# A change to a kernel

A Trainium2 kernel in raw Bass. Each change is traced through the code before it is run; then its result is given, and at the end why.

## The inputs

From the reference program:

~~~python
kernel_name = 'mk_metaformer_d1_conv_nchw256_r4_d8863b'
~~~

The reference program's inputs, by name, type and shape:

~~~text
x: float32 [16, 64, 56, 56]
L0_conv_weight: float32 [64, 64, 3, 3]
L0_conv_bias: float32 [64]
L0_ffn_W_gat: float32 [64, 16]
L0_ffn_att_src: float32 [4, 4]
L0_ffn_att_dst: float32 [4, 4]
L0_ffn_b_gat: float32 [16]
L0_ffn_ln_gamma: float32 [16]
L0_ffn_ln_beta: float32 [16]
L0_ffn_W1: float32 [4, 64, 128]
L0_ffn_b1: float32 [4, 128]
L0_ffn_W2: float32 [4, 128, 64]
L0_ffn_b2: float32 [4, 64]
L0_ffn_edge_index: int32 [2, 262144]
~~~

## The kernel

This version passes the check below. Parts that the changes do not touch are left out, as marked.

~~~python
from contextlib import ExitStack, contextmanager
import concourse.bass as bass
from concourse import mybir
F32 = mybir.dt.float32
BF16 = mybir.dt.bfloat16
F16 = mybir.dt.float16
I32 = mybir.dt.int32
U32 = mybir.dt.uint32
U16 = mybir.dt.uint16
ALU = mybir.AluOpType
ACT = mybir.ActivationFunctionType
AX = mybir.AxisListType
P = 128
B, CH, HGT, WID = 16, 64, 56, 56
# ... lines 15 to 20 left out
M = B * HGT * WID
TOK = 112
TOK_TILES = HALF // TOK
GROUP = 36
FLAT = B * CH * HGT * WID
GROUPS_P = -(-FLAT // (GROUP * P))
QCHUNKS = 17
QGROUPS = GROUPS_P // QCHUNKS
FLAT_P = GROUPS_P * GROUP
assert QCHUNKS * QGROUPS == GROUPS_P
# ... lines 31 to 35 left out
ECOLS = EDGES // P
HEADS, DIM = 4, 4
FEAT = HEADS * DIM
ROW = FEAT + 2 * HEADS
VALS = FEAT + HEADS
# ... lines 41 to 44 left out
NQ = M // P
SORT_TILES = 64
SG = ECOLS // SORT_TILES
# ... lines 48 to 53 left out
U = 4
UNIT_RUN_BITS = 7
UG = 4
G = UG * U
# ... lines 58 to 64 stand in the diff
ALL_PLACES = PLACES + SG * RUN_COLS
assert 1 << RUN_BITS == RUN and 1 << UNIT_RUN_BITS == U * P // RUN == P
BLKS = NB + 1
EXPERTS, HID = 4, 128
# ... lines 69 to 77 left out
def link(eng, instr, sig):
    instr.then_inc(sig.sem, 1)
    sig.k += 1
    eng.wait_ge(sig.sem, sig.value)
def hold(eng, sem, value, turns):
    eng.wait_ge(sem, value)
    eng.sem_inc(turns, 1)
@contextmanager
def rolled(eng, start, stop, sig, per_trip):
    first = sig.value
    with eng.Fori(start, stop) as i:
        sig.base, sig.k = (i - start) * per_trip + first, 0
        yield i
        assert sig.k == per_trip, sig.k
    sig.base, sig.k = first + (stop - start) * per_trip, 0
def build(nc, x, conv_w, conv_b, w_gat, att_src, att_dst, b_gat, ln_g, ln_b, w1, b1, w2, b2, edges, out):
    ctx = ExitStack()
    with ctx:
        def sb(name, shape, dt=F32):
            return ctx.enter_context(nc.sbuf_tensor(name, shape, dt))
        def sems(names):
            return {n: ctx.enter_context(nc.semaphore(n)) for n in names.split()}
# ... lines 100 to 103 left out
        x1_d = dram("x1_d", [B * CHUNKS, P, CHUNK])
        t_d = dram("t_d", [B * CHUNKS, P, CHUNK])
        mlp_d = dram("mlp_d", [B * CHUNKS, 2, P, 2, CHUNK])
        node_d = dram("node_d", [M, ROW])
        edge_d = dram("edge_d", [P * ALL_PLACES, RUN * FIELDS], F16)
        blk_d = dram("blk_d", [P * ID_W], I32)
        gate_d = dram("gate_d", [NQ // GQ, GQ, 3 * EXPERTS, P], BF16)
# ... lines 111 to 119 left out
        eps_t = sb("eps_t", [P, 1])
        scratch_i = sb("scratch_i", [P, P], I32)
        cbias = sb("cbias", [P, 1])
        proj = sb("proj", [P, 2, ROW])
        att = sb("att", [P, 2, FEAT])
        attw = sb("attw", [P, FEAT])
        vecs = sb("vecs", [P, 3, FEAT])
# ... lines 127 to 134 left out
        with ExitStack() as ph:
            def tb(name, shape, dt=F32):
                return ph.enter_context(nc.sbuf_tensor(name, shape, dt))
# ... lines 138 to 143 left out
            X, D = [], []
# ... lines 145 to 149 left out
            dev = tb("dev", [TOK, TOK_TILES, 2])
# ... lines 151 to 214 left out
            def _(sp):
# ... lines 216 to 218 left out
                for h in range(2):
# ... lines 220 to 222 left out
                    sp.dma_start(proj[a:a + CH, h, 0:FEAT], w_gat).then_inc(s["weights_loaded"], 16)
                    sp.dma_start(w1s[a:a + CH], w1.rearrange("e d f -> d e f")).then_inc(s["weights_loaded"], 16)
                for k, v in enumerate((b_gat, ln_g, ln_b)):
                    sp.dma_start(vecs[:, k, :], v.rearrange("(k f) -> k f", k=1).broadcast_to([P, FEAT])).then_inc(s["weights_loaded"], 16)
                for k, v in enumerate((att_src, att_dst)):
                    sp.dma_start(att[:, k, :], v.rearrange("(k h) d -> k (h d)", k=1).broadcast_to([P, FEAT])).then_inc(s["weights_loaded"], 16)
# ... lines 229 to 234 left out
                def load_x(b, k):
                    for h in range(2):
                        sp.dma_start(X[k][h * CH:(h + 1) * CH].rearrange("p c n -> p (c n)"), pixels(x, b, h)).then_inc(s[f"x_loaded{k}"], 16)
# ... lines 238 to 251 left out
                for k in range(2):
                    sp.wait_ge(s[f"xn_stored{k}"], B // 2 * 32)
# ... lines 254 to 268 left out
                for k in range(2):
                    sp.wait_ge(s[f"q_stored{k}"], (QCHUNKS + 1 - k) // 2 * 16)
                def load_c(b, k):
                    for h in range(2):
# ... lines 273 to 275 left out
                        sp.dma_start(X[k][h * CH:(h + 1) * CH].rearrange("p c n -> p (c n)"), pixels(x, b, h)).then_inc(s[f"c_loaded{k}"], 16)
# ... lines 277 to 280 left out
                def store_pair(i, more):
                    for k in range(2):
                        b = i * 2 + k
                        hold(sp, s["summed"], b + 1, s["sp_turns"])
                        sp.dma_start(x1_d[bass.ds(b * CHUNKS, CHUNKS)].rearrange("c p n -> p c n"), X[k]).then_inc(s[f"x1_stored{k}"], 16)
# ... lines 286 to 288 left out
                        sp.dma_start(t_d[bass.ds(b * CHUNKS, CHUNKS)].rearrange("c p n -> p c n"), D[k]).then_inc(s[f"t_stored{k}"], 16)
# ... lines 290 to 299 left out
                for k in range(2):
                    sp.wait_ge(s[f"x1_stored{k}"], B // 2 * 16)
                    sp.wait_ge(s[f"t_stored{k}"], B // 2 * 16)
                sp.wait_ge(s["rows_stored"], B * 32)
                sp.wait_ge(s["blk_stored"], 16)
            @block.gpsimd
            def _(pool):
                step = Signal(s["pstep"])
# ... lines 308 to 354 left out
                for k in range(2):
                    pool.wait_ge(sent[k], SG // 2 * RUN_COLS * 16)
# ... lines 357 to 361 left out
            def variance_of(pe, k, done):
                squares = S[:].rearrange("p c n -> p (c n)")
                for j in range(TOK_TILES):
                    mm = pe.matmul(C[0:TOK, k, VAR_AT + j * 2:VAR_AT + (j + 1) * 2], squares[:, j * TOK:(j + 1) * TOK],
                                   halves[:].rearrange("p (h c) -> p h c", h=2)[:, :, 0], start=True, stop=True)
                mm.then_inc(done, 1)
# ... lines 368 to 374 left out
            def _(pe):
                pe.wait_ge(s["const_ready"], 1)
                pe.wait_ge(s["counted"], 1)
                n = NB * SG // 4
# ... lines 379 to 387 left out
                def sort_step(g, k, j):
                    if j == 0 and not (isinstance(g, int) and g < 2):
                        pe.wait_ge(s["group_out"], g - 1)
                    pe.wait_ge(s["spread_steps"], g * 2 + j + 1)
                    fields = wide_rec[:, j].rearrange("p v c t -> p (v c) t")
                    for t in range(STEP):
                        mm = pe.matmul(C[:, k, 0:FIELDS * SLOT_COLS], hot_lo[:, j, :, t], fields[:, :, t],
                                       start=(j == 0 and t == 0), stop=(j == 1 and t == STEP - 1))
                    mm.then_inc(s["step_sums"], 1)
                def norm_pair(i):
                    for k in range(2):
# ... lines 399 to 402 left out
                        mean_of(pe, X[k], s["mean_ready"])
                        pe.wait_ge(s["squared"], b + 1)
                        variance_of(pe, k, s["var_ready"])
# ... lines 406 to 408 left out
                with pe.Fori(1, B // 2) as i:
                    norm_pair(i)
                for k in range(2):
                    for j in range(2):
                        sort_step(k, k, j)
                with pe.Fori(1, SG // 4) as i:
# ... lines 415 to 420 stand in the diff
                        for t in range(TAPS):
                            r0 = c * CHUNK_ROWS + t // 3
                            mm = pe.matmul(A[:, c, 0:CHUNK], cw_t[:, t, :], Q[k][:, r0:r0 + CHUNK_ROWS, t % 3:t % 3 + WID],
                                           start=(t == 0), stop=(t == TAPS - 1))
                    mm.then_inc(s["conv_done"], 1)
                def project(b, k):
                    if not (isinstance(b, int) and b == 0):
                        pe.wait_ge(s["rows_ready"], b)
                    tokens = D[k].rearrange("p c n -> p (c n)")
                    for j in range(TOK_TILES):
                        mm = pe.matmul(C[0:TOK, 2 + j // 7, (j % 7) * 2 * ROW:(j % 7 + 1) * 2 * ROW],
                                       tokens[:, j * TOK:(j + 1) * TOK], proj[:].rearrange("p s f -> p (s f)"), start=True, stop=True)
# ... lines 433 to 452 stand in the diff
                    image_pair(i)
                image_pair(B // 2 - 1, True)
                project(B - 1, 1)
            @block.scalar
            def _(act):
# ... lines 458 to 460 left out
                def group_out(i, k):
                    act.wait_ge(s["step_sums"], i * 4 + k * 2 + 2)
                    if not (isinstance(i, int) and i == 0):
                        act.wait_ge(sent[k], i * (RUN_COLS * 16))
                    act.copy(run_slots[:, k].rearrange("p c v -> p v c"),
                             C[:, k, 0:FIELDS * SLOT_COLS].rearrange("p (v c) -> p v c", v=FIELDS)).then_inc(s["group_out"], 1)
                def deviations(eps, k, ready):
                    act.activation(dev[:].rearrange("p j h -> p (j h)"), C[0:TOK, k, VAR_AT:VAR_AT + 2 * TOK_TILES], ACT.Sqrt, bias=eps[0:TOK]).then_inc(ready, 1)
                with act.Fori(0, B // 2) as i:
                    for k in range(2):
# ... lines 471 to 473 left out
                        deviations(eps_c, k, s["deviated"])
                for k in range(2):
                    group_out(0, k)
# ... lines 477 to 488 stand in the diff
                        act.activation(S[:], D[k], ACT.Square).then_inc(s["squared2"], 1)
# ... lines 490 to 500 stand in the diff
                step = Signal(s["vstep"])
                def L(instr):
                    link(dve, instr, step)
                dve.wait_ge(s["edges_loaded"], 32)
                field_i = run[:].bitcast(I32)
                L(dve.tensor_scalar(field_i, dst[:], BLK_BITS, None, ALU.arith_shift_right))
                L(dve.tensor_copy(blk_h[:], field_i))
                by_group = mask_h[:].rearrange("p (g t) -> p g t", g=SG)
                for b in range(NB):
                    L(dve.tensor_scalar(mask_h[:], blk_h[:], float(b), None, ALU.is_equal))
                    for n in (SORT_TILES // 2, SORT_TILES // 4):
                        L(dve.tensor_tensor(by_group[:, :, 0:n], by_group[:, :, 0:n], by_group[:, :, n:2 * n], ALU.add))
                    L(dve.tensor_reduce(count[:, b, :], by_group[:, :, 0:SORT_TILES // 4], AX.X, ALU.add))
                dve.engine_nop().then_inc(s["counted"], 1)
                by_step = field_i.rearrange("p (n t) -> p n t", t=STEP)
                rest_i = pos[:].bitcast(I32)
# ... lines 517 to 522 left out
                L(dve.scalar_tensor_tensor(out=rec[:, :, 1, :], in0=by_step, scalar=float(P), in1=rest_i.rearrange("p (n t) -> p n t", t=STEP), op0=ALU.add, op1=ALU.add))
# ... lines 524 to 526 left out
                n = NB * SG // 4
                runs_i = field_i[:, 0:NB * SG]
                dve.wait_ge(s["const_ready"], 1)
                dve.wait_ge(s["prefix_ready"], 1)
                L(dve.tensor_scalar(banks(runs_i), C[:, :, 0:n], float(RUN - 1), None, ALU.add))
                L(dve.tensor_scalar(runs_i, runs_i, RUN_BITS, None, ALU.arith_shift_right))
                L(dve.tensor_copy(flat_runs, runs_i))
                L(dve.tensor_tensor_scan(flat_before, flat_runs, zeros_h[:], 0.0, ALU.add, ALU.add))
                L(dve.tensor_tensor(flat_before, flat_before, flat_runs, ALU.subtract))
                L(dve.tensor_reduce(start_b[:], runs, AX.X, ALU.add))
                L(dve.tensor_scalar(units_i[:], start_b[:], float(P - 1), None, ALU.add))
                L(dve.tensor_scalar(units_i[:], units_i[:], UNIT_RUN_BITS, None, ALU.arith_shift_right))
                L(dve.tensor_copy(units_b[:], units_i[:]))
                L(dve.tensor_tensor_scan(end_b[:], units_b[:], zero_row[:, 0:NB], 0.0, ALU.add, ALU.add))
                L(dve.tensor_tensor(start_b[:], end_b[:], units_b[:], ALU.subtract))
                L(dve.tensor_scalar(start_b[:], start_b[:], float(P), None, ALU.mult))
                L(dve.tensor_tensor(passed[:], end_b[:].rearrange("p (k n) -> p k n", k=1).broadcast_to([P, ID_W, NB]),
                                    unit_no[:].rearrange("p (n k) -> p n k", k=1).broadcast_to([P, ID_W, NB]), ALU.is_le))
                L(dve.tensor_reduce(unit_blk[:], passed[:], AX.X, ALU.add))
                L(dve.tensor_scalar(unit_blk_i[:], unit_blk[:], float(NB - 1), float(HI), ALU.min, ALU.mult))
                dve.engine_nop().then_inc(s["blocks_ready"], 1)
                L(dve.tensor_tensor(start_b[:], start_b[:], before[:, :, 0], ALU.subtract))
                L(dve.tensor_tensor(shift_g[:, :, 0:NB].rearrange("p g b -> p b g"), before,
                                    start_b[:].rearrange("p (b k) -> p b k", k=1).broadcast_to([P, NB, SG]), ALU.add))
                L(dve.tensor_scalar(shift_g[:, :, NB], lane[:, 0:SG], float(P * RUN_COLS), float(P * PLACES), ALU.mult, ALU.add))
                L(dve.tensor_copy(runs_g[:, :, 0:NB], runs.rearrange("p b g -> p g b")))
                L(dve.memset(runs_g[:, :, NB:BLKS], 0.0))
                L(dve.tensor_tensor_scan(local[:].rearrange("p g b -> p (g b)"), keep[:].rearrange("p g b -> p (g b)"),
                                         runs_g.rearrange("p g b -> p (g b)"), 0.0, ALU.mult, ALU.add))
# ... lines 556 to 559 left out
                L(dve.tensor_scalar(before, local[:, :, 0:NB].rearrange("p g b -> p b g"), float(RUN), -1.0, ALU.mult, ALU.add))
# ... lines 561 to 571 left out
                def one_hot_step(i, k, j):
                    g = i * 2 + k
                    if not (isinstance(g, int) and g == 0):
                        dve.wait_ge(s["step_sums"], g * 2 + j - 1)
                    cols = bass.ds((g * 2 + j) * STEP, STEP)
                    def over(v, n):
                        return v.rearrange("p (k t) -> p k t", k=1).broadcast_to([P, n, STEP])
                    L(dve.tensor_tensor(hot_lo[:, j], lane_h[:], over(slot_lo[:, cols], P), ALU.is_equal))
                    L(dve.tensor_tensor(hot_col, lane_h[:, 0:SLOT_COLS, :], over(slot_col[:, cols], SLOT_COLS), ALU.is_equal))
                def spread_step(i, k, j):
                    dve.tensor_tensor(wide_rec[:, j], hot_col.rearrange("p (k c) t -> p k c t", k=1).broadcast_to([P, FIELDS, SLOT_COLS, STEP]),
                                      rec[:, bass.ds(i * 4 + k * 2 + j, 1), :, :].rearrange("p k v t -> p v k t").broadcast_to([P, FIELDS, SLOT_COLS, STEP]),
                                      ALU.mult).then_inc(s["spread_steps"], 1)
                def group_places(i, k):
                    here = bass.ds(i * 2 + k, 1)
                    L(dve.tensor_tensor(reached[:], local[:, here, :].broadcast_to([P, RUN_COLS, BLKS]),
                                        run_no[:].rearrange("p (c k) -> p c k", k=1).broadcast_to([P, RUN_COLS, BLKS]), ALU.is_le))
                    L(dve.tensor_tensor(reached[:], reached[:], delta[:, here, :].broadcast_to([P, RUN_COLS, BLKS]), ALU.mult))
                    L(dve.tensor_reduce(place[:], reached[:], AX.X, ALU.add))
                    L(dve.tensor_tensor(place_i[:], place[:], run_no[:], ALU.add))
                    L(dve.tensor_scalar(place_p[:], place_i[:], P - 1, None, ALU.bitwise_and))
                    L(dve.tensor_scalar(place_i[:], place_i[:], LO_BITS, None, ALU.arith_shift_right))
                    if not (isinstance(i, int) and i == 0):
                        dve.wait_ge(sent[k], i * (RUN_COLS * 16))
                    dve.scalar_tensor_tensor(out=slots[:, k, :].bitcast(I32), in0=place_p[:], scalar=float(ALL_PLACES), in1=place_i[:],
                                             op0=ALU.mult, op1=ALU.add).then_inc(s["group_slots"], 1)
                SORT_LINKS = 2 * 2 + 6
                def quantise(vals, whole, quant, n):
# ... lines 600 to 605 left out
                    L(dve.tensor_scalar(ginv[:, 0:n], ginv[:, 0:n], 128.0, None, ALU.mult))
                    L(dve.tensor_scalar(gscale[:, 0:n], gscale[:, 0:n], 1.0 / 128.0, None, ALU.mult))
                    L(dve.tensor_tensor(vals, vals, wide(ginv[:, 0:n]), ALU.mult))
                    L(dve.tensor_scalar(vals, vals, MAGIC, MAGIC + 127.0, ALU.add, ALU.min))
                    L(dve.tensor_scalar(whole, vals, MAGIC - 128.0, MAGIC, ALU.max, ALU.subtract))
                    return dve.tensor_tensor(quant, whole, wide(gscale[:, 0:n]), ALU.mult)
# ... lines 612 to 620 left out
                for h in range(2):
                    a = slice(h * CH, (h + 1) * CH)
                    for k in range(2):
                        L(dve.tensor_tensor(attw[a, :], proj[a, h, 0:FEAT], att[a, k, :], ALU.mult))
                        L(dve.tensor_reduce(proj[a, h, FEAT + k * HEADS:FEAT + (k + 1) * HEADS],
                                            attw[a, :].rearrange("p (h d) -> p h d", h=HEADS), AX.X, ALU.add))
# ... lines 627 to 630 left out
                per_image = NB // B
                def scale(t, done):
                    flat, split = t.rearrange("p c n -> p (c n)"), 3 * 4 * TOK
                    L(dve.tensor_tensor(flat[:, 0:split].rearrange("p (k n) -> p k n", k=3), flat[:, 0:split].rearrange("p (k n) -> p k n", k=3),
                                        A[:, 0:3, 0:4 * TOK], ALU.mult))
                    dve.tensor_tensor(flat[:, split:HALF], flat[:, split:HALF], A[:, 3, 0:HALF - split], ALU.mult).then_inc(done, 1)
                def norm_pair(i):
                    for k in range(2):
# ... lines 639 to 642 left out
                        dve.tensor_tensor(D[k], X[k], A[:, :, 0:CHUNK], ALU.subtract).then_inc(s["centred"], 1)
                        rank(b * per_image)
                        dve.wait_ge(s["deviated"], b + 1)
                        dve.reciprocal(rstd[:], dev[:]).then_inc(s["rstd_ready"], 1)
# ... lines 647 to 652 left out
                with rolled(dve, 1, B // 2, step, 2 * (1 + per_image * 4)) as i:
                    norm_pair(i)
                for r in range(B * per_image, NB):
# ... lines 656 to 661 left out
                L(dve.tensor_scalar(slot_i, slot_i, RUN - 1, None, ALU.bitwise_and))
                L(dve.scalar_tensor_tensor(out=slot_col, in0=rest_i, scalar=float(RUN), in1=slot_i, op0=ALU.mult, op1=ALU.add))
                def quantise_chunk(i, k):
                    dve.wait_ge(s[f"f_loaded{k}"], i * 16 + 16)
# ... lines 666 to 704 stand in the diff
            nodes = tb("nodes", [P, NQ, ROW])
            acc = tb("acc", [P, NQ, VALS])
            srt = tb("srt", [P, TILES, FIELDS], F16)
            lo = srt[:, :, 2]
            hi = tb("hi", [P, TILES], BF16)
            src_no = tb("src_no", [P, TILES], I32)
            blk_row = tb("blk_row", [1, P * ID_W], I32)
            amax = tb("amax", [P, HEADS])
            amax_t = tb("amax_t", [HEADS, 1])
            amax_d = tb("amax_d", [HEADS, HEADS])
            na = tb("na", [P, NQ, HEADS])
            nb = tb("nb", [P, NQ, HEADS])
            lo_hot = tb("lo_hot", [P, UNROLL, G, P])
            hi_hot = tb("hi_hot", [P, UNROLL, G, HI])
            lo_hot_t = tb("lo_hot_t", [P, G, P])
            dst_rows = tb("dst_rows", [P, 2, UG, HI, HEADS])
            gath = tb("gath", [P, BUFS, G, ROW])
            places = tb("places", [P, BUFS, G], U32)
            picked = tb("picked", [P, G, HEADS, HI])
            adst = tb("adst", [P, G, HEADS])
            shift = tb("shift", [P, G, HEADS])
            logit = tb("logit", [P, G, HEADS])
            weight = tb("weight", [P, G, HEADS])
            vals = tb("vals", [P, G, VALS])
            spread = tb("spread", [P, G, HI, VALS])
# ... lines 730 to 733 left out
            s = sems(
                "nodes_loaded sorted_loaded src_ready vstep2 amax_rows amax_turned amax_diag amax_spread self_logits self_weights "
                "lo_hot_ready dst_rows_ready turned turned_copied picked_ready picked_read logits_ready weights_ready rows_used "
                "spread_ready scattered places_ready pool_turns2 sp_turns2 act_turns2 "
                "t_loaded0 t_loaded1 t_used0 t_used1 hidden gelu_ready pair_done pair_out "
                "squares_ready sqvar_ready sqrt_ready exp_in exp_ready gates_split gates_turned gates_copied gates_stored"
            )
            mlp_stored = [ctx.enter_context(nc.semaphore(f"mlp_stored{h}")) for h in range(2)]
            gathered = [ctx.enter_context(nc.semaphore(f"gathered{k}")) for k in range(BUFS)]
            gate_stored = [ctx.enter_context(nc.semaphore(f"gate_stored{k}")) for k in range(GATE_BUFS)]
            block = ph.enter_context(nc.Block())
            parts = nodes[:].rearrange("p q f -> p (q f)")[:, 0:NQ * 3 * EXPERTS // 2].bitcast(BF16).rearrange("p (q e) -> p q e", e=3 * EXPERTS)
            def over_nodes(v, n):
                return v.rearrange("p (k f) -> p k f", k=1).broadcast_to([P, NQ, n])
            def bank_of(u):
                return 1 + u // 2, u % 2 * HI * VALS
            def unit_blocks(eng, g):
                return nc.values_load_multi_w_load_instructions(
                    blk_row[0:1, bass.ds(g * UG, UG)], engines=[eng.engine], min_val=0, max_val=NQ - HI,
# ... lines 753 to 760 stand in the diff
                sp.dma_start(blk_row[:], blk_d.rearrange("(k n) -> k n", k=1)).then_inc(s["sorted_loaded"], 16)
                for k in range(4):
                    n = NQ // 4
                    sp.dma_start(nodes[:, k * n:(k + 1) * n, :], node_d.rearrange("(q l) f -> l q f", l=P)[:, k * n:(k + 1) * n, :]).then_inc(s["nodes_loaded"], 16)
                for h in range(2):
                    sp.dma_start(T[h * CH:(h + 1) * CH], t_d[0, h * CH:(h + 1) * CH]).then_inc(s[f"t_loaded{h}"], 16)
                with sp.Fori(1, MLP_CHUNKS) as m:
# ... lines 768 to 770 left out
                for k in range(NQ // GQ):
                    sp.wait_ge(s["gates_copied"], k + 1)
                    sp.dma_start(gate_d[k].rearrange("q e l -> (q e) l"), gate_rows[:, k % GATE_BUFS, :]).then_inc(gate_stored[k % GATE_BUFS], 16)
                for k in range(GATE_BUFS):
                    sp.wait_ge(gate_stored[k], 16 * len(range(k, NQ // GQ, GATE_BUFS)))
            @block.gpsimd
# ... lines 777 to 795 stand in the diff
                act.activation(nb[:], nb[:], ACT.Exp).then_inc(s["self_weights"], 1)
                def turned_copy(g, half):
                    act.wait_ge(s["turned"], g * 2 + half + 1)
                    if not (isinstance(g, int) and g == 0):
                        act.wait_ge(s["picked_ready"], g * 2 - 1 + half)
                    for c in range(2):
                        t = half * G // 2 + c * 4
# ... lines 803 to 819 left out
                def stage_dst(g, k):
                    if not (isinstance(g, int) and g < 2):
                        act.wait_ge(s["picked_ready"], g * 2 - 2)
                        act.sem_inc(s["act_turns2"], 1)
                    qs = unit_blocks(act, g)
                    for v in range(UG):
                        act.copy(dst_rows[:, k % 2, v], nodes[:, bass.ds(qs[v], HI), FEAT + HEADS:ROW]).then_inc(s["dst_rows_ready"], 1)
# ... lines 827 to 833 stand in the diff
                        stage_dst(g + 3, k + 3)
                    if with_mlp:
                        gelu(m, h, 1)
                        pair_out(m, h, 0)
                        gelu(m, h, 2)
                    if left >= 2:
# ... lines 840 to 842 left out
                    if left >= 1:
                        weigh(g + 1)
                    if left >= 2:
# ... lines 846 to 857 left out
                for k in range(UNROLL):
                    body(0, k, True)
                with act.Fori(1, MLP_TRIPS) as i:
                    for k in range(UNROLL):
                        body(i, k, True)
# ... lines 863 to 869 stand in the diff
                act.wait_ge(s["squares_ready"], 1)
                act.activation(acc[:, :, 0:FEAT], nodes[:, :, 0:FEAT], ACT.Square).then_inc(s["sqvar_ready"], 1)
                act.wait_ge(s["squares_ready"], 2)
                act.activation(na[:, :, 1], na[:, :, 0], ACT.Sqrt, bias=eps_t[:], scale=1.0 / FEAT).then_inc(s["sqrt_ready"], 1)
                act.wait_ge(s["exp_in"], 1)
                act.activation(nb[:], nb[:], ACT.Exp).then_inc(s["exp_ready"], 1)
            @block.tensor
            def _(pe):
                pe.wait_ge(s["amax_rows"], 1)
                pe.transpose(C[0:HEADS, 1, 0:P], amax[:], ident[:]).then_inc(s["amax_turned"], 1)
                pe.wait_ge(s["amax_diag"], 1)
                pe.matmul(A[:, 3, 0:HEADS], ones[0:HEADS, :], amax_d[:], start=True, stop=True).then_inc(s["amax_spread"], 1)
                def turn(g, k, half):
# ... lines 883 to 886 left out
                    for j in range(G // 2):
                        mm = pe.transpose(A[:, j // 4, (j % 4) * P:(j % 4 + 1) * P], lo_hot[:, k, half * G // 2 + j, :], ident[:])
                    mm.then_inc(s["turned"], 1)
                def pick_dst(g, k, half):
# ... lines 891 to 893 left out
                    pe.wait_ge(s["dst_rows_ready"], g * UG + (half + 1) * UG // 2)
                    for t in range(half * G // 2, (half + 1) * G // 2):
                        mm = pe.matmul(C[:, 0, t * HI * HEADS:(t + 1) * HI * HEADS], lo_hot_t[:, t, :],
                                       dst_rows[:, k % 2, t // U].rearrange("p h f -> p (h f)"), start=True, stop=True)
                    mm.then_inc(s["picked_ready"], 1)
                def scatter(g, k, units):
                    if units[0] == 0:
                        pe.wait_ge(s["spread_ready"], g + 1)
                    for u in units:
                        bank, at = bank_of(u)
                        for j in range(U):
                            mm = pe.matmul(C[:, bank, at:at + HI * VALS], lo_hot[:, k, u * U + j, :],
# ... lines 906 to 921 left out
                    a = slice(e % 2 * CH, (e % 2 + 1) * CH)
                    mm = pe.matmul(A[a, 3, 0:CHUNK], w2s[:, e, :], hid[:], start=True, stop=True)
                    if e % 2:
                        mm.then_inc(s["pair_done"], 1)
# ... lines 926 to 932 stand in the diff
                                down(m, h, e - 1)
                            if e < EXPERTS:
                                up(m, h, e)
                    mlp_step(0)
                    scatter(g, k, range(0, 2))
                    mlp_step(1)
                    scatter(g, k, range(2, UG))
                    mlp_step(2)
                    if turns:
                        turn(g + 2, k2, 0)
                    mlp_step(3)
                    if turns:
# ... lines 945 to 947 left out
                    if turns:
# ... lines 949 to 955 left out
                for k in range(UNROLL):
                    body(0, k, True)
                with pe.Fori(1, MLP_TRIPS) as i:
                    for k in range(UNROLL):
                        body(i, k, True)
# ... lines 961 to 967 stand in the diff
                        pe.wait_ge(s["gates_split"], 1)
                    if k >= 4:
                        pe.wait_ge(s["gates_copied"], k - 3)
                    pe.transpose(A[0:GQ * 3 * EXPERTS, k % 4, 0:P // 2].bitcast(BF16), parts[:, k * GQ:(k + 1) * GQ, :].rearrange("p q e -> p (q e)"), ident_h[:]).then_inc(s["gates_turned"], 1)
            @block.vector
            def _(dve):
                step = Signal(s["vstep2"])
                def L(instr):
                    link(dve, instr, step)
                dve.wait_ge(s["sorted_loaded"], 32)
                mixed_i = spread[:].rearrange("p t h v -> p (t h v)").bitcast(I32)[:, 0:TILES]
                L(dve.tensor_copy(mixed_i, srt[:, :, 1]))
                L(dve.tensor_scalar(src_no[:], mixed_i, P - 1, None, ALU.bitwise_and))
                dve.scalar_tensor_tensor(out=src_no[:], in0=srt[:, :, 0], scalar=float(P), in1=src_no[:], op0=ALU.mult, op1=ALU.add).then_inc(s["src_ready"], 1)
                L(dve.tensor_scalar(mixed_i, mixed_i, LO_BITS, None, ALU.arith_shift_right))
                L(dve.tensor_copy(hi[:], mixed_i))
                def one_hots(g, k):
                    L(dve.tensor_tensor(hi_hot[:, k], lane[:, 1:HI + 1].rearrange("p (k h) -> p k h", k=1).broadcast_to([P, G, HI]),
                                        hi[:, bass.ds(g * G, G)].rearrange("p (t k) -> p t k", k=1).broadcast_to([P, G, HI]), ALU.is_equal))
                    dve.tensor_tensor(lo_hot[:, k], lane[:].rearrange("p (k h) -> p k h", k=1).broadcast_to([P, G, P]),
                                      lo[:, bass.ds(g * G, G)].rearrange("p (t k) -> p t k", k=1).broadcast_to([P, G, P]),
# ... lines 989 to 992 left out
                a_src, a_dst = nodes[:, :, FEAT:FEAT + HEADS], nodes[:, :, FEAT + HEADS:ROW]
                dve.tensor_reduce(amax[:], a_src.rearrange("p q f -> p f q"), AX.X, ALU.max).then_inc(s["amax_rows"], 1)
                dve.wait_ge(s["amax_turned"], 1)
                L(dve.tensor_reduce(amax_t[:], C[0:HEADS, 1, 0:P], AX.X, ALU.max))
                dve.tensor_scalar(amax_d[:], ident[0:HEADS, 0:HEADS], amax_t[:], None, ALU.mult).then_inc(s["amax_diag"], 1)
                dve.wait_ge(s["amax_spread"], 1)
                L(dve.tensor_copy(amax[:], A[:, 3, 0:HEADS]))
                def leaky(out_t, v):
                    return dve.scalar_tensor_tensor(out=out_t, in0=v, scalar=0.2, in1=v, op0=ALU.mult, op1=ALU.max)
                L(dve.tensor_tensor(na[:], a_dst, over_nodes(amax[:], HEADS), ALU.add))
                L(leaky(na[:], na[:]))
                L(dve.tensor_tensor(nb[:], a_src, a_dst, ALU.add))
                L(leaky(nb[:], nb[:]))
                dve.tensor_tensor(nb[:], nb[:], na[:], ALU.subtract).then_inc(s["self_logits"], 1)
                dve.wait_ge(s["self_weights"], 1)
                L(dve.tensor_copy(acc[:, :, FEAT:VALS], nb[:]))
                for h in range(HEADS):
                    L(dve.tensor_tensor(acc[:, :, h * DIM:(h + 1) * DIM], nodes[:, :, h * DIM:(h + 1) * DIM],
                                        nb[:, :, h:h + 1].broadcast_to([P, NQ, DIM]), ALU.mult))
                def per_edge(v):
                    return v.rearrange("p (k f) -> p k f", k=1).broadcast_to([P, G, HEADS])
                def logits(g, i, k):
                    dve.wait_ge(s["picked_ready"], g * 2 + 2)
                    dve.tensor_tensor(picked[:], C[:, 0, 0:G * HI * HEADS].rearrange("p (t h f) -> p t f h", t=G, h=HI),
                                      hi_hot[:, k].rearrange("p t (k h) -> p t k h", k=1).broadcast_to([P, G, HEADS, HI]),
                                      ALU.mult).then_inc(s["picked_read"], 1)
                    dve.wait_ge(s["picked_read"], g + 1)
                    L(dve.tensor_reduce(adst[:], picked[:], AX.X, ALU.add))
                    L(dve.tensor_tensor(shift[:], adst[:], per_edge(amax[:]), ALU.add))
                    L(leaky(shift[:], shift[:]))
                    dve.wait_ge(gathered[k % BUFS], (i * (UNROLL // BUFS) + k // BUFS + 1) * (G * 16))
                    L(dve.tensor_tensor(adst[:], adst[:], gath[:, k % BUFS, :, FEAT:FEAT + HEADS], ALU.add))
                    L(leaky(adst[:], adst[:]))
                    dve.tensor_tensor(logit[:], adst[:], shift[:], ALU.subtract).then_inc(s["logits_ready"], 1)
                def add_up(g):
                    qs = unit_blocks(dve, g)
                    for u in range(UG):
                        bank, at = bank_of(u)
                        if u % 2 == 0:
                            dve.wait_ge(s["scattered"], g * 2 + bank)
                        here = acc[:, bass.ds(qs[u], HI), :]
                        L(dve.tensor_tensor(here, here, C[:, bank, at:at + HI * VALS].rearrange("p (h v) -> p h v", h=HI), ALU.add))
                def spread_out(g, k):
                    dve.wait_ge(s["weights_ready"], g + 1)
                    L(dve.tensor_copy(vals[:, :, FEAT:VALS], weight[:]))
                    h4 = vals[:, :, 0:FEAT].rearrange("p t (h d) -> p t h d", h=HEADS)
                    dve.tensor_tensor(h4, gath[:, k % BUFS, :, 0:FEAT].rearrange("p t (h d) -> p t h d", h=HEADS),
                                      weight[:].rearrange("p t (h k) -> p t h k", k=1).broadcast_to([P, G, HEADS, DIM]),
                                      ALU.mult).then_inc(s["rows_used"], 1)
                    dve.wait_ge(s["rows_used"], g + 1)
                    dve.tensor_tensor(spread[:], hi_hot[:, k].rearrange("p t (h k) -> p t h k", k=1).broadcast_to([P, G, HI, VALS]),
                                      vals[:].rearrange("p t (k v) -> p t k v", k=1).broadcast_to([P, G, HI, VALS]),
# ... lines 1045 to 1051 stand in the diff
                    if left >= 1:
                        logits(g + 1, i + (k + 1) // UNROLL, (k + 1) % UNROLL)
                    add_up(g)
                logits(0, 0, 0)
# ... lines 1056 to 1062 stand in the diff
                L(dve.reciprocal(nb[:], na[:]))
                dev = nodes[:, :, 0:FEAT]
                for h in range(HEADS):
                    L(dve.tensor_tensor(dev[:, :, h * DIM:(h + 1) * DIM], agg[:, :, h * DIM:(h + 1) * DIM],
                                        nb[:, :, h:h + 1].broadcast_to([P, NQ, DIM]), ALU.mult))
                L(dve.tensor_tensor(dev, dev, over_nodes(vecs[:, 0, :], FEAT), ALU.add))
# ... lines 1069 to 1080 stand in the diff
                L(dve.tensor_scalar(na[:], nb[:], 1.0 / HEADS, None, ALU.mult))
                rank, beat = acc[:, :, 0:EXPERTS], acc[:, :, EXPERTS]
                for e in range(EXPERTS):
                    L(dve.memset(rank[:, :, e], float(EXPERTS - 1 - e)))
                for e in range(EXPERTS):
                    for f in range(e + 1, EXPERTS):
                        L(dve.tensor_tensor(beat, na[:, :, e], na[:, :, f], ALU.is_ge))
                        L(dve.tensor_tensor(rank[:, :, e], rank[:, :, e], beat, ALU.subtract))
                        L(dve.tensor_tensor(rank[:, :, f], rank[:, :, f], beat, ALU.add))
                top, total = acc[:, :, EXPERTS], acc[:, :, EXPERTS + 1]
                L(dve.tensor_reduce(top, na[:], AX.X, ALU.max))
                dve.tensor_tensor(nb[:], na[:], acc[:, :, EXPERTS:EXPERTS + 1].broadcast_to([P, NQ, EXPERTS]), ALU.subtract).then_inc(s["exp_in"], 1)
                dve.wait_ge(s["exp_ready"], 1)
                L(dve.tensor_scalar(rank, rank, 1.5, None, ALU.is_lt))
                L(dve.tensor_tensor(nb[:], nb[:], rank, ALU.mult))
                L(dve.tensor_reduce(total, nb[:], AX.X, ALU.add))
                L(dve.reciprocal(top, total))
                L(dve.tensor_tensor(nb[:], nb[:], acc[:, :, EXPERTS:EXPERTS + 1].broadcast_to([P, NQ, EXPERTS]), ALU.mult))
                for r in range(3):
                    part = parts[:, :, r * EXPERTS:(r + 1) * EXPERTS]
                    if r < 2:
                        L(dve.tensor_copy(part, nb[:]))
                        L(dve.tensor_tensor(nb[:], nb[:], part, ALU.subtract))
                    else:
                        dve.tensor_copy(part, nb[:]).then_inc(s["gates_split"], 1)
                for k in range(NQ // GQ):
# ... lines 1107 to 1110 left out
        with ExitStack() as ph:
            def tb(name, shape, dt=F32):
                return ph.enter_context(nc.sbuf_tensor(name, shape, dt))
# ... lines 1114 to 1122 left out
            ROUNDS = B // 4
# ... lines 1124 to 1127 left out
            def _(sp):
# ... lines 1129 to 1131 left out
                def load_gates(pair, half):
                    sp.dma_start(gate_t[:, half], gate_d.rearrange("k q e l -> e (k q) l")[:, bass.ds(pair * PAIR_Q, PAIR_Q), :]).then_inc(s[f"gate_loaded{half}"], 16)
# ... lines 1134 to 1187 left out
            def _(dve):
                def add_x1(r, t):
                    dve.wait_ge(s["folded"], (r * STEPS + t + 1) * 4)
                    dve.tensor_tensor(X1[:, t % NBUF], X1[:, t % NBUF], C[:, t % 2, 0:CHUNK], ALU.add).then_inc(s["summed3"], 1)
                def round_of(r, first):
                    for t in range(STEPS):
                        dve.wait_ge(chunk_in[t % NBUF], (r * (STEPS // NBUF) + t // NBUF + 1) * 32)
                        for h in range(2):
                            for j in range(2):
# ... lines 1197 to 1200 left out
                                dve.tensor_tensor(gated[:, w % 4, :], mlp[:, t % NBUF, h, j, :], A[:, w % 4, 0:CHUNK], ALU.mult).then_inc(s["gated_ready"], 1)
# ... lines 1202 to 1223 left out
~~~

## The check

Each version is built for the chip and then run in the instruction-level simulator with its race detector on. The run must end, and the outputs must be finite and agree with the reference within bounds. A version can fail by a data race, a semaphore race, a deadlock, NaN or inf, wrong values, a read of memory that it has not written, or a refusal by the build. The simulator fills memory that was never written with NaN and refuses most reads of bytes that still belong to an earlier tile.

## Change 1, to the kernel above

~~~diff
--- before.py
+++ after.py
@@ -58,7 +58,7 @@
 BUFS = 4
 UNROLL = 4
 MAX_UNITS = (EDGES + SG * NB * (RUN - 1) + NB * (U * P - RUN)) // (U * P)
-NG = -(-MAX_UNITS // (UG * UNROLL)) * UNROLL
+NG = -(-MAX_UNITS // UG)
 TILES = NG * G
 ID_W = -(-NG * UG // P)
 PLACES = TILES // RUN
@@ -415,6 +415,8 @@
                     for k in range(2):
                         for j in range(2):
                             sort_step(i * 2 + k, k, j)
+                for j in range(2):
+                    sort_step(SG // 2, 0, j)
                 def convolve(i, k):
                     pe.wait_ge(s[f"c_loaded{k}"], i * 64 + 64)
                     for c in range(CHUNKS):
@@ -433,20 +435,21 @@
                     mm.then_inc(s["projected"], 1)
                 def image_pair(i, last=False):
                     for k in range(2):
-                        b, g = i * 2 + k, i * 2 + k + SG // 2
+                        b, g = i * 2 + k, i * 2 + k + SG // 2 + 1
                         pe.wait_ge(s["summed"], b + 1)
                         mean_of(pe, X[k], s["mean2_ready"])
                         if not (isinstance(b, int) and b == 0):
                             project(b - 1, 1 - k)
                         pe.wait_ge(s["squared2"], b + 1)
-                        variance_of(pe, 1 - k, s["var2_ready"])
-                        sort_step(g, k, 0)
+                        variance_of(pe, k, s["var2_ready"])
+                        if not (last and k == 1):
+                            sort_step(g, 1 - k, 0)
                         pe.wait_ge(s["rstd2_ready"], b + 1)
                         spread_rstd(pe, s["rstd2_spread"])
                         pe.wait_ge(s["tokens_ready"], b + 1)
                         if not (last and k == 1):
                             convolve(i + k, 1 - k)
-                        sort_step(g, k, 1)
+                            sort_step(g, 1 - k, 1)
                 convolve(0, 0)
                 image_pair(0)
                 with pe.Fori(1, B // 2 - 1) as i:
@@ -477,12 +480,13 @@
                 with act.Fori(1, SG // 4) as i:
                     for k in range(2):
                         group_out(i, k)
+                group_out(SG // 4, 0)
                 def rows_out(b):
                     act.wait_ge(s["projected"], b + 1)
                     if not (isinstance(b, int) and b == 0):
                         act.wait_ge(s["rows_stored"], b * 32)
                     act.copy(rows[:].rearrange("p (k j) f -> p k (j f)", k=2), C[0:TOK, 2:4, 0:14 * ROW]).then_inc(s["rows_ready"], 1)
-                def image_pair(i):
+                def image_pair(i, last=False):
                     for k in range(2):
                         b = i * 2 + k
                         act.wait_ge(s["centred2"], b + 1)
@@ -490,11 +494,13 @@
                         if not (isinstance(b, int) and b == 0):
                             rows_out(b - 1)
                         act.wait_ge(s["var2_ready"], b + 1)
-                        deviations(eps_t, 1 - k, s["deviated2"])
-                        group_out(i + SG // 4, k)
+                        deviations(eps_t, k, s["deviated2"])
+                        if not (last and k == 1):
+                            group_out(i + SG // 4 + k, 1 - k)
                 image_pair(0)
-                with act.Fori(1, B // 2) as i:
+                with act.Fori(1, B // 2 - 1) as i:
                     image_pair(i)
+                image_pair(B // 2 - 1, True)
                 rows_out(B - 1)
             @block.vector
             def _(dve):
@@ -666,39 +672,46 @@
                     if not (isinstance(i, int) and i == 0):
                         dve.wait_ge(s[f"q_stored{k}"], i * 16)
                     quantise(F[k], Fq[k], Fq[k], QGROUPS).then_inc(s["quantised"], 1)
-                def quantise_and_sort(i):
-                    for k in range(2):
-                        quantise_chunk(i, k)
-                        for j in range(2):
-                            one_hot_step(i, k, j)
-                            spread_step(i, k, j)
-                        group_places(i, k)
-                quantise_and_sort(0)
-                with rolled(dve, 1, SG // 4, step, 2 * (9 + SORT_LINKS)) as i:
-                    quantise_and_sort(i)
-                quantise_chunk(QCHUNKS // 2, 0)
-                def image_pair(i):
-                    for k in range(2):
-                        b = i * 2 + k
-                        one_hot_step(i + SG // 4, k, 0)
+                def quantise_and_sort(i, k):
+                    quantise_chunk(i, k)
+                    for j in range(2):
+                        one_hot_step(i, k, j)
+                        spread_step(i, k, j)
+                    group_places(i, k)
+                for k in range(2):
+                    quantise_and_sort(0, k)
+                with rolled(dve, 1, QCHUNKS // 2, step, 2 * (9 + SORT_LINKS)) as i:
+                    for k in range(2):
+                        quantise_and_sort(i, k)
+                quantise_and_sort(QCHUNKS // 2, 0)
+                def image_pair(i, last=False):
+                    for k in range(2):
+                        b, at = i * 2 + k, (i + SG // 4 + k, 1 - k)
+                        sorts = not (last and k == 1)
+                        if sorts:
+                            one_hot_step(*at, 0)
                         dve.wait_ge(s["conv_done"], b + 1)
                         dve.scalar_tensor_tensor(out=X[k], in0=A[:, :, 0:CHUNK], scalar=cbias[:], in1=X[k],
                                                  op0=ALU.add, op1=ALU.add).then_inc(s["summed"], 1)
-                        spread_step(i + SG // 4, k, 0)
+                        if sorts:
+                            spread_step(*at, 0)
                         dve.wait_ge(s["mean2_ready"], b + 1)
                         if not (isinstance(i, int) and i == 0):
                             dve.wait_ge(s[f"t_stored{k}"], i * 16)
                         dve.tensor_tensor(D[k], X[k], A[:, :, 0:CHUNK], ALU.subtract).then_inc(s["centred2"], 1)
-                        group_places(i + SG // 4, k)
+                        if sorts:
+                            group_places(*at)
                         dve.wait_ge(s["deviated2"], b + 1)
                         dve.reciprocal(rstd[:], dev[:]).then_inc(s["rstd2_ready"], 1)
-                        one_hot_step(i + SG // 4, k, 1)
-                        spread_step(i + SG // 4, k, 1)
+                        if sorts:
+                            one_hot_step(*at, 1)
+                            spread_step(*at, 1)
                         dve.wait_ge(s["rstd2_spread"], b + 1)
                         scale(D[k], s["tokens_ready"])
                 image_pair(0)
-                with rolled(dve, 1, B // 2, step, 2 * (1 + SORT_LINKS)) as i:
+                with rolled(dve, 1, B // 2 - 1, step, 2 * (1 + SORT_LINKS)) as i:
                     image_pair(i)
+                image_pair(B // 2 - 1, True)
         with ExitStack() as ph:
             def tb(name, shape, dt=F32):
                 return ph.enter_context(nc.sbuf_tensor(name, shape, dt))
@@ -753,8 +766,9 @@
                     skip_runtime_bounds_check_because="the blocks are clamped to the last one where they are made")[1]
             MLP_CHUNKS = B * CHUNKS
             MLP_TRIPS = MLP_CHUNKS * 2 // UNROLL
-            TRIPS = NG // UNROLL
-            assert MLP_TRIPS < TRIPS
+            TRIPS = -(-NG // UNROLL)
+            LAST = NG - (TRIPS - 1) * UNROLL
+            assert MLP_TRIPS < TRIPS and UG == 4 and LAST >= 3
             @block.sync
             def _(sp):
                 sp.dma_start(srt[:].rearrange("p c k -> p (c k)"), edge_d.rearrange("(p n) e -> p (n e)", p=P)[:, 0:TILES * FIELDS]).then_inc(s["sorted_loaded"], 16)
@@ -777,19 +791,23 @@
             def _(pool):
                 step = Signal(s["places_ready"])
                 pool.wait_ge(s["src_ready"], 1)
-                def gather(i, k):
+                def gather(i, k, n):
                     if not (isinstance(i, int) and i == 0):
-                        pool.wait_ge(s["rows_used"], (i - 1) * BUFS + k + 1)
-                    link(pool, pool.tensor_copy(places[:, k, :].bitcast(I32), src_no[:, bass.ds((i * BUFS + k) * G, G)]), step)
+                        pool.wait_ge(s["rows_used"], (i - 1) * BUFS + k + n)
+                    link(pool, pool.tensor_copy(places[:, k:k + n, :].bitcast(I32).rearrange("p n t -> p (n t)"),
+                                                src_no[:, bass.ds((i * BUFS + k) * G, n * G)]), step)
                     pool.sem_inc(s["pool_turns2"], 1)
-                    for j in range(G):
-                        pool.indirect_dma_start(gath[:, k, j, :], None, node_d,
-                                                bass.IndirectOffsetOnAxis(ap=places[:, k, j:j + 1], axis=0)).then_inc(gathered[k], 16)
-                for k in range(BUFS):
-                    gather(0, k)
-                with rolled(pool, 1, NG // BUFS, step, BUFS) as i:
-                    for k in range(BUFS):
-                        gather(i, k)
+                    for b in range(k, k + n):
+                        for j in range(G):
+                            pool.indirect_dma_start(gath[:, b, j, :], None, node_d,
+                                                    bass.IndirectOffsetOnAxis(ap=places[:, b, j:j + 1], axis=0)).then_inc(gathered[b], 16)
+                for k in range(0, BUFS, 2):
+                    gather(0, k, 2)
+                with rolled(pool, 1, NG // BUFS, step, BUFS // 2) as i:
+                    for k in range(0, BUFS, 2):
+                        gather(i, k, 2)
+                for k in range(0, NG % BUFS, 2):
+                    gather(NG // BUFS, k, min(2, NG % BUFS - k))
             @block.scalar
             def _(act):
                 act.wait_ge(s["self_logits"], 1)
@@ -827,7 +845,7 @@
                 def body(i, k, with_mlp, last=False):
                     g = i * UNROLL + k
                     m, h = i * (UNROLL // 2) + k // 2, k % 2
-                    left = UNROLL - 1 - k if last else UNROLL
+                    left = LAST - 1 - k if last else UNROLL
                     if with_mlp:
                         gelu(m, h, 0)
                     if left >= 3:
@@ -863,7 +881,7 @@
                 with act.Fori(MLP_TRIPS, TRIPS - 1) as i:
                     for k in range(UNROLL):
                         body(i, k, False)
-                for k in range(UNROLL):
+                for k in range(LAST):
                     body(TRIPS - 1, k, False, True)
                 for h in range(2):
                     act.wait_ge(mlp_stored[h], MLP_CHUNKS * 16)
@@ -926,7 +944,7 @@
                 def body(i, k, with_mlp, last=False):
                     g, k2 = i * UNROLL + k, (k + 2) % UNROLL
                     m, h = i * (UNROLL // 2) + k // 2, k % 2
-                    turns = not last or k + 2 < UNROLL
+                    turns = not last or k + 2 < LAST
                     def mlp_step(e):
                         if with_mlp:
                             if e:
@@ -961,7 +979,7 @@
                 with pe.Fori(MLP_TRIPS, TRIPS - 1) as i:
                     for k in range(UNROLL):
                         body(i, k, False)
-                for k in range(UNROLL):
+                for k in range(LAST):
                     body(TRIPS - 1, k, False, True)
                 for k in range(NQ // GQ):
                     if k == 0:
@@ -1045,7 +1063,7 @@
                                       ALU.mult).then_inc(s["spread_ready"], 1)
                 def body(i, k, last=False):
                     g = i * UNROLL + k
-                    left = UNROLL - 1 - k if last else UNROLL
+                    left = LAST - 1 - k if last else UNROLL
                     spread_out(g, k)
                     if left >= 2:
                         one_hots(g + 2, (k + 2) % UNROLL)
@@ -1056,7 +1074,7 @@
                 with rolled(dve, 0, TRIPS - 1, step, UNROLL * (5 + UG + 2)) as i:
                     for k in range(UNROLL):
                         body(i, k)
-                for k in range(UNROLL):
+                for k in range(LAST):
                     body(TRIPS - 1, k, True)
                 agg, den = acc[:, :, 0:FEAT], acc[:, :, FEAT:VALS]
                 L(dve.tensor_scalar(na[:], den, 1e-16, None, ALU.add))
@@ -1069,12 +1087,14 @@
                 L(dve.tensor_reduce(na[:, :, 0], dev, AX.X, ALU.add))
                 L(dve.tensor_scalar(na[:, :, 1], na[:, :, 0], 1.0 / FEAT, None, ALU.mult))
                 dve.tensor_tensor(dev, dev, na[:, :, 1:2].broadcast_to([P, NQ, FEAT]), ALU.subtract).then_inc(s["squares_ready"], 1)
+                scaled = lo_hot[:].rearrange("p b t l -> p (b t l)")[:, 0:NQ * FEAT].rearrange("p (q f) -> p q f", q=NQ)
+                dve.wait_ge(s["squares_ready"], 1)
+                L(dve.tensor_tensor(scaled, dev, over_nodes(vecs[:, 1, :], FEAT), ALU.mult))
                 dve.wait_ge(s["sqvar_ready"], 1)
                 dve.tensor_reduce(na[:, :, 0], agg, AX.X, ALU.add).then_inc(s["squares_ready"], 1)
+                L(dve.tensor_reduce(nb[:], scaled.rearrange("p q (h d) -> p q d h", h=HEADS), AX.X, ALU.add))
                 dve.wait_ge(s["sqrt_ready"], 1)
                 L(dve.reciprocal(na[:, :, 2], na[:, :, 1]))
-                L(dve.tensor_tensor(dev, dev, over_nodes(vecs[:, 1, :], FEAT), ALU.mult))
-                L(dve.tensor_reduce(nb[:], dev.rearrange("p q (h d) -> p q d h", h=HEADS), AX.X, ALU.add))
                 L(dve.tensor_tensor(nb[:], nb[:], na[:, :, 2:3].broadcast_to([P, NQ, EXPERTS]), ALU.mult))
                 L(dve.tensor_reduce(amax[:], vecs[:, 2, :].rearrange("p (h d) -> p d h", h=HEADS), AX.X, ALU.add))
                 L(dve.tensor_tensor(nb[:], nb[:], over_nodes(amax[:], EXPERTS), ALU.add))
~~~

### Trace

1. The diff, hunk by hunk.
- Constants: `NG = -(-MAX_UNITS // UG)`; TILES, ID_W and PLACES follow.
- PE phase 1: `sort_step(SG // 2, 0, j)` is added before `convolve`. In `image_pair`, g shifts by 1, the sort uses C bank `1 - k`, variance uses C bank `k`, and the last image does no sort.
- ACT phase 1: an added `group_out(SG // 4, 0)`, shifted indices, a peeled last pair.
- DVE phase 1: sorting of group 16 joins the last quantise chunk; `at = (i + SG // 4 + k, 1 - k)`; last pair peeled.
- Phase 2: TRIPS rounds up, LAST is new; gathers go in pairs with one `places` copy; ACT, PE and DVE epilogues run LAST bodies.
- DVE tail: `scaled` in `lo_hot` replaces the in-place multiply of `dev`; the reduce into `nb` moves up.

2. Sizes. The old image sort covered `SG // 2` to `SG // 2 + 15`, so SG = 32. `by_group` needs ECOLS = 32·64 = 2048, so EDGES = 262144. U = 4 and `U * P // RUN == P` give RUN = 4. HI is not printed; the bank expressions (`u % 2 * HI * VALS`, `t * HI * HEADS` with G = 16) suit HI = 8, so NB = 392/8 = 49. MAX_UNITS = (262144 + 4704 + 24892)//512 = 569. The old NG is 144, the new 143. TRIPS = 36, LAST = 3. MLP_TRIPS is 32 if CHUNKS is 4 (A has four banks), so the assert holds. TILES = 2288, PLACES = 572, ID_W = 5 as before. 572 units cover 569. `mixed_i` takes 2288 words of the 2560 in `spread`. The filling of `edge_d` lies in left-out lines.

3. Does each sort group still occur once? DVE: pairs 0 to 7 give groups 0 to 15, then `quantise_and_sort(8, 0)` gives 16. Image b uses (i+8+k, 1−k): b=0 is (8,1) = 17, b=1 is (9,0) = 18, b=14 is (15,1) = 31, and b=15 skips. PE has g = b+17 with bank 1−k: 17 in bank 1, 18 in bank 0. ACT has the same pair. All 32 occur, with slot parity equal to g's parity on all three engines.

4. Semaphore values at the seam. PE for group 16 waits `group_out` 15, so group 14, the last in bank 0, has been copied; it also waits `spread_steps` 33 and 34, which DVE makes in the quantise phase. ACT's `group_out(8, 0)` waits `step_sums` 34. DVE at b=0 waits `step_sums` 33 for `hot_lo[:, 0]`, met by group 16 j=0. `group_places(8, 1)` waits `sent[1]` at 8 groups, right for slot 1's ninth group. Nothing here needs a later increment.

5. Could the image loop deadlock? At b=0, PE runs `convolve(0,0)`, then waits `summed`. DVE's one-hot needs only step_sums 33, then conv_done, then spread_step (35), mean2, centred2. ACT squares; PE does variance and sort j=0. ACT's deviations release `rstd2_ready`; DVE makes spread 36, waits rstd2_spread, scales. PE passes tokens_ready, convolves, sorts j=1; ACT's `group_out` passes at step_sums 36. At b=15 all three engines skip together, so the cycle closes.

6. Do variance and sort collide in C? At image b, variance writes bank k and sort writes bank 1−k. Under the Trainium skill's PSUM page, a `start=True` matmul clears the written bits of its bank, which would break an open sort accumulation in the same bank. Sort j=0 and j=1 of one image both sit in bank 1−k, and the next variance into 1−k follows j=1 on PE. That variance must follow ACT's `group_out` read of the same bank: it waits `squared2` b+2, incremented by a Square behind `group_out` in ACT's strict FIFO. For b=0, variance in bank 0 waits `squared2` 1, behind `group_out(8,0)`. The next sort in bank k follows that variance too, so `deviations` has finished reading bank k. No engine pair is left on one bank.

7. `rolled` counts. The quantise trip has two `quantise_and_sort` calls, unchanged at 2·(9+10). An image trip has four one-hot links, six place links and one in `scale`, times two: 2·(1+10), as stated. The loop is 1 to 7 and the peeled pair uses integer 7. The assertions hold.

8. Gathers. First trip: k=0 and 2, n=2, no wait. i=1, k=0 waits `rows_used` 2, so both buffers 0 and 1 have been consumed, and their offset DMAs landed before that consumption. i=34, k=2 waits 132+4 = 136, covering group 135. Tail with i=35: k=0, n=2 reads `src_no` 2240 to 2272; k=2, n=1 reads 2272 to 2288 after `rows_used` 139, i.e. group 138 in buffer 2. Per-trip links are 2 = `BUFS // 2`. Can pairing hang? Groups 4i and 4i+1 need row use through 4i−3, whose gathers came earlier. `pool_turns2` now counts half as fast; no printed line waits on it.

9. Epilogue of LAST = 3. Trip 34 ends at g=139 with left 4: `stage_dst(142)`, g+2 = 141, weigh 140; all exist. Last trip: k=0 has left 2, so g+2 = 142 is done and no stage; k=1 weighs 142; k=2 has left 0. PE `turns` holds for k=0 only (142). DVE does `one_hots(142)`, then `logits` 141 and 142. `unit_blocks` for 142 reads 568 to 572 of 640. The three engines agree with 143 gathers.

10. `scaled` in `lo_hot`. It is float32 with 4·16·128 = 8192 elements; 392·16 = 6272 fit. Who still reads it? PE's last `scatter`; DVE's `add_up(142)` waits `scattered` for both banks, so those matmuls are complete, and later PE work reads `parts`. The new DVE read of `dev` waits `squares_ready` 1 on its own writer, which the Trainium skill's VectorE page asks for because same-engine order is no completion. ACT only reads `nodes` then, so nothing conflicts. `nb`'s former readers were linked, and in the tail ACT touches `nb` only after `exp_in`. `na[:, :, 1]` is written by ACT after `squares_ready` 2; the mean's reader finished at 1. `dev` has no later reader before `parts` overwrites it, and `parts` is written after sqvar_ready. The arithmetic is unchanged.

11. Weighing. No step gave a fault. The riskiest new access is variance into the bank that `group_out` has just read, closed by `pe.wait_ge(s["squared2"], b + 1)`; next is `lo_hot` as scratch, closed by `dve.wait_ge(s["scattered"], g * 2 + bank)`. What remains is the left-out fill code with PLACES = 572. The forecast is a pass.

Verdict before the run: it passes the check (chance of passing: 87 in 100).

### Result

The version passed the check.

## Why change 1 passed

A near version failed with a data race:

~~~text
RaceCondition: Single-core race (core 0)
READ(nodes) without proper synchronization with prior op WRITE(nodes) which is DVE instruction #3513, but this READ is only synchronized with DVE instructions through #3512.
Prior Instruction I-7980 : DVE TensorTensor wait:S[vstep2]>=1597 out=[dt.float32@nodes_set:[[9408, 128], [24, 392], [1, 16]]] in=[dt.float32@nodes_set:[[9408, 128], [24, 392], [1, 16]], dt.float32@na_set+1:[[1568, 128], [4, 392], [0, 16]]] op=AluOpType.subtract  update:S[squares_ready]++1
[cut]
~~~

From that version to this one:

~~~diff
--- before.py
+++ after.py
@@ -1089,4 +1089,5 @@
                 dve.tensor_tensor(dev, dev, na[:, :, 1:2].broadcast_to([P, NQ, FEAT]), ALU.subtract).then_inc(s["squares_ready"], 1)
                 scaled = lo_hot[:].rearrange("p b t l -> p (b t l)")[:, 0:NQ * FEAT].rearrange("p (q f) -> p q f", q=NQ)
+                dve.wait_ge(s["squares_ready"], 1)
                 L(dve.tensor_tensor(scaled, dev, over_nodes(vecs[:, 1, :], FEAT), ALU.mult))
                 dve.wait_ge(s["sqvar_ready"], 1)
~~~

The easiest place to break is the DVE tail. The mean subtraction writes `dev`, a view of `nodes`, and increments only `squares_ready`; it is not wrapped in `L`, so `link` adds no wait on its completion. The change then adds a reader right behind it: `L(dve.tensor_tensor(scaled, dev, over_nodes(vecs[:, 1, :], FEAT), ALU.mult))`. The line that keeps it right is `dve.wait_ge(s["squares_ready"], 1)`, placed between them.

The near version differs by that one line and failed. Its message names the prior write as a DVE subtract on `nodes` with `update:S[squares_ready]++1`, and says the READ is synchronized only through DVE #3512, one short of #3513. The reader's id is cut; the multiply is the likely one, since the inserted wait stands just before it.

Before the change the multiply stood behind `dve.wait_ge(s["sqvar_ready"], 1)` and `dve.wait_ge(s["sqrt_ready"], 1)`. ACT makes `sqvar_ready` only after its own wait on `squares_ready` 1, so the subtract had completed by then. Moving the read ahead removed that cover.

The deciding rule is in the message, and the Trainium skill's VectorE page supports it: the DRAIN does not make a same-engine read-after-write safe.

The trace in hindsight. Step 10 decided it: it found the new read of `dev` and the wait on `squares_ready` 1. Step 11 ranked other accesses as riskiest, though the near version broke at this one.

The closure of `lo_hot` in step 10 stands too: the body shown calls `add_up(g)`, which holds `dve.wait_ge(s["scattered"], g * 2 + bank)`.

Step 2 inferred HI, and NB from it, from partial lines; step 6 leans on the left-out `mean_of` and `spread_rstd`, and step 9 on left-out lines of the bodies. The pass settles the doubt about the fill with PLACES = 572 for the simulator; the chip was not run.

To carry over. When a read moves ahead of waits on another engine, check whether those waits also covered the same engine's own write of that operand; on VectorE, queue order alone does not make the read safe.
